# Selective-scan pipeline: decay ring reduced to three PSUM banks, double-buffered Pool scan states, and a new list of state indices weighted on GpSimd

A Trainium2 kernel in raw Bass, reviewed for correctness before it was run.

## The reference

~~~python
import numpy as np
import jax
import jax.numpy as jnp
def _softmax(x, axis=-1):
    return jax.nn.softmax(x, axis=axis)
def _gelu(x):
    return jax.nn.gelu(x, approximate=True)
def _silu(x):
    return jax.nn.silu(x)
def _sigmoid(x):
    return jax.nn.sigmoid(x)
def _layernorm(x, axis=-1, eps=1e-05):
    m = jnp.mean(x, axis=axis, keepdims=True)
    v = jnp.var(x, axis=axis, keepdims=True)
    return (x - m) / jnp.sqrt(v + eps)
def _scatter_add(tgt, idx, src, axis=0):
    return tgt.at[idx].add(src)
def _segment_sum(src, seg, n):
    return jax.ops.segment_sum(src, seg, n)
kernel_name = 'mk_xattn_ffn_d1_seqx_r8_34cb50'
def setup_inputs(seed: int=0):
    np.random.seed(seed)
    _w = jnp.asarray
    def _rec_inputs():
        import jax
        import jax.numpy as jnp
        _rk = jax.random.key(seed)
        x = 4.136e-05 + 0.9999 * jax.random.normal(jax.random.fold_in(_rk, 1), (4, 256, 256), jnp.float32)
        _lenS = 256 - jax.random.randint(jax.random.fold_in(_rk, 7), (4,), 0, max(1, 256 // 4) + 1, jnp.int32)
        _lenS2 = 256 - jax.random.randint(jax.random.fold_in(_rk, 8), (4,), 0, max(1, 256 // 4) + 1, jnp.int32)
        _ctx_1024P = jax.random.normal(jax.random.fold_in(_rk, 11), (4, 16, 128), jnp.float32)
        _ctx_1024c = jax.random.dirichlet(jax.random.fold_in(_rk, 511), 0.3 * jnp.ones((16,), jnp.float32), (4, 256))
        _ctx_1024t = jnp.einsum('bsk,bkd->bsd', _ctx_1024c, _ctx_1024P)
        _ctx_1024t = _ctx_1024t * jax.lax.rsqrt(jnp.mean(jnp.square(_ctx_1024t)) + 1e-12) * 0.953939
        ctx_1024 = -0.000292821 + 1.00034 * (_ctx_1024t + 0.3 * jax.random.normal(jax.random.fold_in(_rk, 611), (4, 256, 128), jnp.float32))
        return (x, ctx_1024)
    x, ctx_1024 = _rec_inputs()
    def _L0_xattn_setup():
        import jax, jax.numpy as jnp
        import numpy as np
        import math
        B, L, DM = (2, 256, 128)
        DS, DC, EXP = (16, 4, 2)
        DI = EXP * DM
        DR = math.ceil(DM / 16)
        DT_MIN, DT_MAX, DT_FLOOR = (0.001, 0.1, 0.0001)
        def _ssm_forward(hidden_states, z, in_proj_w, conv_w, conv_b, x_proj_w, dt_proj_w, dt_proj_b, A_log, D):
            b = hidden_states.shape[0]
            x = jnp.einsum('ed,bld->bel', in_proj_w, hidden_states)
            xp = jnp.pad(x, ((0, 0), (0, 0), (DC - 1, 0)))
            xc = jax.lax.conv_general_dilated(xp, conv_w[:, None, :], window_strides=(1,), padding='VALID', dimension_numbers=('NCH', 'OIH', 'NCH'), feature_group_count=DI)
            u = jax.nn.silu(xc + conv_b[None, :, None])
            x_dbl = jnp.einsum('ke,bel->bkl', x_proj_w, u)
            dt_lo = x_dbl[:, :DR]
            Bm = x_dbl[:, DR:DR + DS]
            Cm = x_dbl[:, DR + DS:]
            delta = jax.nn.softplus(jnp.einsum('er,brl->bel', dt_proj_w, dt_lo) + dt_proj_b[None, :, None])
            A = -jnp.exp(A_log)
            def step(state, xs):
                d_t, B_t, C_t, u_t = xs
                dA = jnp.exp(d_t[..., None] * A)
                state = state * dA + (d_t * u_t)[..., None] * B_t[:, None, :]
                y_t = jnp.einsum('ben,bn->be', state, C_t)
                return (state, y_t)
            xs = (jnp.moveaxis(delta, -1, 0), jnp.moveaxis(Bm, -1, 0), jnp.moveaxis(Cm, -1, 0), jnp.moveaxis(u, -1, 0))
            state0 = jnp.zeros((b, DI, DS), delta.dtype)
            _, ys = jax.lax.scan(step, state0, xs)
            y = jnp.moveaxis(ys, 0, -1)
            y = y + D[None, :, None] * u
            y = y * jax.nn.silu(z)
            return jnp.swapaxes(y, 1, 2)
        key = jax.random.key(seed)
        ks = jax.random.split(key, 8)
        hidden_states = jax.random.normal(ks[0], (B, L, DM), jnp.float32)
        z = jax.random.normal(ks[1], (B, DI, L), jnp.float32)
        in_proj_w = jax.random.normal(ks[2], (DI, DM), jnp.float32) * DM ** (-0.5)
        conv_w = jax.random.normal(ks[3], (DI, DC), jnp.float32) * DC ** (-0.5)
        conv_b = jnp.zeros((DI,), jnp.float32)
        x_proj_w = jax.random.normal(ks[4], (DR + 2 * DS, DI), jnp.float32) * DI ** (-0.5)
        dt_std = DR ** (-0.5)
        dt_proj_w = jax.random.uniform(ks[5], (DI, DR), jnp.float32, -dt_std, dt_std)
        dt = jnp.exp(jax.random.uniform(ks[6], (DI,), jnp.float32) * (math.log(DT_MAX) - math.log(DT_MIN)) + math.log(DT_MIN))
        dt = jnp.clip(dt, DT_FLOOR)
        dt_proj_b = dt + jnp.log(-jnp.expm1(-dt))
        A_log = jnp.log(jnp.broadcast_to(jnp.arange(1, DS + 1, dtype=jnp.float32), (DI, DS)))
        D = jnp.ones((DI,), jnp.float32)
        return dict(hidden_states=hidden_states, z=z, in_proj_w=in_proj_w, conv_w=conv_w, conv_b=conv_b, x_proj_w=x_proj_w, dt_proj_w=dt_proj_w, dt_proj_b=dt_proj_b, A_log=A_log, D=D)
    _L0_xattn_all = _L0_xattn_setup()
    _L0_xattn_in = {k: v for k, v in _L0_xattn_all.items() if k in ('in_proj_w', 'conv_w', 'conv_b', 'x_proj_w', 'dt_proj_w', 'dt_proj_b', 'A_log', 'D')}
    del _L0_xattn_all
    def _L0_ffn_setup():
        import jax, jax.numpy as jnp
        import numpy as np
        D_MODEL = 256
        HIDDEN = 4 * D_MODEL
        B, S = (2, 512)
        def bit_linear(x, w, b):
            gamma_x = jnp.clip(jnp.max(jnp.abs(x), axis=-1, keepdims=True), 1e-05, None)
            scale_x = 127.0 / gamma_x
            x_dq = jnp.clip(jnp.round(x * scale_x), -128.0, 127.0) / scale_x
            x_ste = x + jax.lax.stop_gradient(x_dq - x)
            gamma_w = jnp.clip(jnp.mean(jnp.abs(w)), 1e-05, None)
            w_dq = jnp.clip(jnp.round(w / gamma_w), -1.0, 1.0) * gamma_w
            w_ste = w + jax.lax.stop_gradient(w_dq - w)
            return jnp.einsum('bsd,hd->bsh', x_ste, w_ste) + b
        key = jax.random.key(seed)
        ks = jax.random.split(key, 7)
        std = 0.02
        return {'x': jax.random.normal(ks[0], (B, S, D_MODEL), dtype=jnp.float32), 'gate_w': jax.random.normal(ks[1], (HIDDEN, D_MODEL), dtype=jnp.float32) * std, 'gate_b': jnp.zeros((HIDDEN,), dtype=jnp.float32), 'val_w': jax.random.normal(ks[2], (HIDDEN, D_MODEL), dtype=jnp.float32) * std, 'val_b': jnp.zeros((HIDDEN,), dtype=jnp.float32), 'out_w': jax.random.normal(ks[3], (D_MODEL, HIDDEN), dtype=jnp.float32) * std, 'out_b': jnp.zeros((D_MODEL,), dtype=jnp.float32)}
    _L0_ffn_all = _L0_ffn_setup()
    _L0_ffn_in = {k: v for k, v in _L0_ffn_all.items() if k in ('gate_w', 'gate_b', 'val_w', 'val_b', 'out_w', 'out_b')}
    del _L0_ffn_all
    return {'x': x, 'ctx_1024': ctx_1024, 'L0_xattn_in_proj_w': _L0_xattn_in['in_proj_w'], 'L0_xattn_conv_w': _L0_xattn_in['conv_w'], 'L0_xattn_conv_b': _L0_xattn_in['conv_b'], 'L0_xattn_x_proj_w': _L0_xattn_in['x_proj_w'], 'L0_xattn_dt_proj_w': _L0_xattn_in['dt_proj_w'], 'L0_xattn_dt_proj_b': _L0_xattn_in['dt_proj_b'], 'L0_xattn_A_log': _L0_xattn_in['A_log'], 'L0_xattn_D': _L0_xattn_in['D'], 'L0_ffn_gate_w': _L0_ffn_in['gate_w'], 'L0_ffn_gate_b': _L0_ffn_in['gate_b'], 'L0_ffn_val_w': _L0_ffn_in['val_w'], 'L0_ffn_val_b': _L0_ffn_in['val_b'], 'L0_ffn_out_w': _L0_ffn_in['out_w'], 'L0_ffn_out_b': _L0_ffn_in['out_b']}
def reference(x, ctx_1024, L0_xattn_in_proj_w, L0_xattn_conv_w, L0_xattn_conv_b, L0_xattn_x_proj_w, L0_xattn_dt_proj_w, L0_xattn_dt_proj_b, L0_xattn_A_log, L0_xattn_D, L0_ffn_gate_w, L0_ffn_gate_b, L0_ffn_val_w, L0_ffn_val_b, L0_ffn_out_w, L0_ffn_out_b):
    import jax
    import jax.numpy as jnp
    def _L0_xattn_ref(hidden_states, z, in_proj_w, conv_w, conv_b, x_proj_w, dt_proj_w, dt_proj_b, A_log, D):
        import jax, jax.numpy as jnp
        import numpy as np
        import math
        B, L, DM = (2, 256, 128)
        DS, DC, EXP = (16, 4, 2)
        DI = EXP * DM
        DR = math.ceil(DM / 16)
        DT_MIN, DT_MAX, DT_FLOOR = (0.001, 0.1, 0.0001)
        def _ssm_forward(hidden_states, z, in_proj_w, conv_w, conv_b, x_proj_w, dt_proj_w, dt_proj_b, A_log, D):
            b = hidden_states.shape[0]
            x = jnp.einsum('ed,bld->bel', in_proj_w, hidden_states)
            xp = jnp.pad(x, ((0, 0), (0, 0), (DC - 1, 0)))
            xc = jax.lax.conv_general_dilated(xp, conv_w[:, None, :], window_strides=(1,), padding='VALID', dimension_numbers=('NCH', 'OIH', 'NCH'), feature_group_count=DI)
            u = jax.nn.silu(xc + conv_b[None, :, None])
            x_dbl = jnp.einsum('ke,bel->bkl', x_proj_w, u)
            dt_lo = x_dbl[:, :DR]
            Bm = x_dbl[:, DR:DR + DS]
            Cm = x_dbl[:, DR + DS:]
            delta = jax.nn.softplus(jnp.einsum('er,brl->bel', dt_proj_w, dt_lo) + dt_proj_b[None, :, None])
            A = -jnp.exp(A_log)
            def step(state, xs):
                d_t, B_t, C_t, u_t = xs
                dA = jnp.exp(d_t[..., None] * A)
                state = state * dA + (d_t * u_t)[..., None] * B_t[:, None, :]
                y_t = jnp.einsum('ben,bn->be', state, C_t)
                return (state, y_t)
            xs = (jnp.moveaxis(delta, -1, 0), jnp.moveaxis(Bm, -1, 0), jnp.moveaxis(Cm, -1, 0), jnp.moveaxis(u, -1, 0))
            state0 = jnp.zeros((b, DI, DS), delta.dtype)
            _, ys = jax.lax.scan(step, state0, xs)
            y = jnp.moveaxis(ys, 0, -1)
            y = y + D[None, :, None] * u
            y = y * jax.nn.silu(z)
            return jnp.swapaxes(y, 1, 2)
        return _ssm_forward(hidden_states, z, in_proj_w, conv_w, conv_b, x_proj_w, dt_proj_w, dt_proj_b, A_log, D)
    def _L0_ffn_ref(x, gate_w, gate_b, val_w, val_b, out_w, out_b):
        import jax, jax.numpy as jnp
        import numpy as np
        D_MODEL = 256
        HIDDEN = 4 * D_MODEL
        B, S = (2, 512)
        def bit_linear(x, w, b):
            gamma_x = jnp.clip(jnp.max(jnp.abs(x), axis=-1, keepdims=True), 1e-05, None)
            scale_x = 127.0 / gamma_x
            x_dq = jnp.clip(jnp.round(x * scale_x), -128.0, 127.0) / scale_x
            x_ste = x + jax.lax.stop_gradient(x_dq - x)
            gamma_w = jnp.clip(jnp.mean(jnp.abs(w)), 1e-05, None)
            w_dq = jnp.clip(jnp.round(w / gamma_w), -1.0, 1.0) * gamma_w
            w_ste = w + jax.lax.stop_gradient(w_dq - w)
            return jnp.einsum('bsd,hd->bsh', x_ste, w_ste) + b
        gate = jax.nn.silu(bit_linear(x, gate_w, gate_b))
        val = bit_linear(x, val_w, val_b)
        return bit_linear(gate * val, out_w, out_b)
    x = x + _L0_xattn_ref(ctx_1024, _layernorm(x, axis=-1), L0_xattn_in_proj_w, L0_xattn_conv_w, L0_xattn_conv_b, L0_xattn_x_proj_w, L0_xattn_dt_proj_w, L0_xattn_dt_proj_b, L0_xattn_A_log, L0_xattn_D)
    x = x + _L0_ffn_ref(_layernorm(x, axis=-1), L0_ffn_gate_w, L0_ffn_gate_b, L0_ffn_val_w, L0_ffn_val_b, L0_ffn_out_w, L0_ffn_out_b)
    return x
_drawn_inputs = setup_inputs
def setup_inputs(seed=0):
    import zlib
    import numpy as np
    out = dict(_drawn_inputs(seed))
    spreads = {'L0_xattn_conv_b': (0.0, 0.1),
     'L0_xattn_D': (1.0, 0.2),
     'L0_ffn_gate_b': (0.0, 0.8),
     'L0_ffn_val_b': (0.0, 0.8),
     'L0_ffn_out_b': (0.0, 0.1)}
    factors = {'L0_xattn_dt_proj_w': 6.254,
     'L0_ffn_gate_w': 4.974,
     'L0_ffn_val_w': 4.63,
     'L0_ffn_out_w': 4.227}
    for name, (base, spread) in spreads.items():
        noise = np.random.default_rng([zlib.crc32(name.encode()), seed]).standard_normal(out[name].shape)
        drawn = base * np.exp(spread * noise) if base else spread * noise
        out[name] = jnp.asarray(drawn.astype(out[name].dtype))
    for name, factor in factors.items():
        out[name] = (out[name] * factor).astype(out[name].dtype)
    return out
~~~

## The kernel before

This version passed the check below.

Parts that the change does not touch are left out, as marked.

~~~python
from contextlib import ExitStack
import concourse.bass as bass
from concourse import mybir
F32 = mybir.dt.float32
BF16 = mybir.dt.bfloat16
ALU = mybir.AluOpType
ACT = mybir.ActivationFunctionType
AX = mybir.AxisListType
P = 128
B, L, DM, DI = 4, 256, 128, 256
G, BG = 2, 2
EH, LB = DI // P, L // P
NS, DR, TAPS = 16, 8, 4
GT = BG * LB
W = BG * L
HID = 4 * DI
HT = HID // P
BANK = 512
CH = HID // BANK
MAGIC = 12582912.0
EPS = 1e-5
FLOOR = 1e-5
QMAX = 127.0
NDR = 4
NDP, NDS = 3, 2
ND = NDP + NDS
NB = 2
NBB = 3
NST = 3
NWS = 4
UNITS = NS * EH
CROW = P
PARTS = 3
VROW = 32
BROWS = VROW + PARTS * PARTS
PE_Z, ACT_Z = (10, 11, 34, 36), (37, 38)
PE_PROJ, ACT_U, ACT_PROJ = 11, 14, 14
PE_PRE, ACT_PRE = (13, 14), (16, 18)
POOL_SOFTPLUS = (10, 11, 12, 13)
DVE_SPLIT, DVE_DELTA = 14, 27
ACT_WSUM, PE_WSUM, DVE_WSUM = (0, 2, 6), 11, 14
ACT_ROUND = (19, 21, 26)
PE_ROWS = (21, 26, 27, 28, 30, 31)
ACT_ROWS = (25, 28, 31, 32, 33, 35)
DVE_CLIP = (32, 34, 39)
DVE_GATED, DVE_STATS, DVE_INPUT = 33, 35, 37
POOL_SKIP, POOL_X1, POOL_RSTD, POOL_X1B = 9, 18, 19, 21
ACT_RND, POOL_PARTS = 40, 20
PE_COLS, ACT_COLS = 38, 41
PE_GATE, ACT_GATE = (39, 44, 51, 53), (44, 47, 56, 58)
PE_VAL, DVE_VAL, DVE_VAL2 = (45, 48, 59, 60), (46, 48, 60, 62), (47, 49, 61, 62)
ACT_QUANT, PE_TURN, ACT_TURN = (52, 54, 65, 68), (49, 54, 65), (53, 61, 67)
PE_OUT, DVE_OUT = (50, 58, 67), (51, 60)
POOL_C = (17, 21, 24, 26, 28)
POOL_WAIT, SUM_WAIT = 3, 6
TURNS, WARM = (6, 6), (20, 3)
def on_pool(i):
    return i // EH in POOL_C
def rank(i):
    return sum(on_pool(k) == on_pool(i) for k in range(i))
def sums_at(j):
    return [i for i in range(max(0, j - SUM_WAIT), j)
            if 0 <= i < G * UNITS and j - (i - i % EH if on_pool(i) else i) == (SUM_WAIT if on_pool(i) else 2)]
SUMS = [i for j in range(G * UNITS + SUM_WAIT + 1) for i in sums_at(j)]
def work_tiles():
    first = ["inp", "ctx0", "conv0", "xin", "xproj", "dtw", "xc00", "conv1", "proj0", "pre00", "pre01", "ctx1"]
    scans = ["xc10", "xc11", "z0", "z1", "proj1", "wsum", "pre10", "pre11"]
    scans += [f"w{m}{k}" for m in "gvo" for k in range(4)] + ["z2", "z3"]
    def tile(g, t, *kinds):
        names = {"gate": [f"gate{g}{t}{c}" for c in range(CH)], "val": [f"val{g}{t}{c}" for c in range(CH)],
                 "turn": [f"gt{g}{t}{k}" for k in range(CH)], "out": [f"out{g}{t}"]}
        return sum((names[kind] for kind in kinds), [])
    scans += ["q00", "q01", "acol00"] + tile(0, 0, "gate") + tile(0, 1, "gate")
    scans += tile(0, 0, "val") + tile(0, 1, "val") + tile(0, 0, "turn", "out")
    scans += tile(0, 2, "gate") + tile(0, 3, "gate") + tile(0, 1, "turn", "out")
    scans += tile(0, 2, "val") + tile(0, 3, "val") + tile(0, 2, "turn", "out")
    last = ["q10"]
    for t in range(GT):
        last += tile(1, t, "gate")
        if t == 0:
            last += ["acol10"]
        if t > 1:
            last += tile(1, t - 2, "turn")
        last += tile(1, t, "val")
        if t > 1:
            last += tile(1, t - 2, "out")
        if t == 0:
            last += tile(0, GT - 1, "turn")
        if t == 1:
            last += ["q11", "acol11"] + tile(0, GT - 1, "out")
    for t in range(GT - 2, GT):
        last += tile(1, t, "turn", "out")
    tiles, used = {}, [0] * 8
    for names, banks in ((first, (0, 1, 2, 3)), (scans, (0, 1)), (last, (4, 5, 6, 7, 0, 1))):
# ... lines 95 to 99 left out
def block_program(nc, x, ctx, in_proj_w, conv_w, conv_b, x_proj_w, dt_proj_w, dt_proj_b, A_log, D,
                  gate_w, gate_b, val_w, val_b, out_w, out_b, out):
    TILE = work_tiles()
    stack = ExitStack()
    with stack:
        def sb(name, shape, dt=F32):
            return stack.enter_context(nc.sbuf_tensor(name, shape, dt))
        def pb(name, shape, dt=F32):
            return stack.enter_context(nc.psum_tensor(name, shape, dt))
        def sem(name):
            return stack.enter_context(nc.semaphore(name))
        ident = sb("ident", [P, P])
        ones = sb("ones", [P, P])
        pick = sb("pick", [CROW, NS], BF16)
        sel = sb("sel", [CROW, NS, P], BF16)
        ctx_in = sb("ctx_in", [P, B * LB, DM])
        x_in = sb("x_in", [P, B * LB, DI])
        inproj = sb("inproj", [P, EH, DM])
        convw = sb("convw", [P, EH, TAPS])
        convb = sb("convb", [P, EH])
        xproj = sb("xproj", [DR + 2 * NS, DI])
        dtw = sb("dtw", [P, EH, DR])
        dtb = sb("dtb", [P, EH])
        alog = sb("alog", [P, EH, NS])
        dskip = sb("dskip", [P, EH])
        wstage = sb("wstage", [P, 3, HT * DI])
        gw = wstage[:, 0].rearrange("p (t d) -> p t d", t=HT)
        vw = wstage[:, 1].rearrange("p (t d) -> p t d", t=HT)
        ow = wstage[:, 2].rearrange("p (t h) -> p t h", t=EH)
        bias_in = sb("bias_in", [P, 2, HID // P])
        obias = sb("obias", [P, DI])
        wtap = sb("wtap", [P, TAPS, EH, DM])
        wtapT = sb("wtapT", [P, TAPS, EH, P])
        inpT = sb("inpT", [P, P])
        ctxT = sb("ctxT", [P, G, BG, L + TAPS - 1])
        xpM = sb("xpM", [P, EH, CROW])
        dtwT = sb("dtwT", [DR, EH, P])
        u = sb("u", [P, G, EH, W])
        proj = sb("proj", [CROW, W])
        split_hi = sb("split_hi", [CROW, W], BF16)
        split_mid = sb("split_mid", [CROW, W], BF16)
        cparts = sb("cparts", [CROW, G, W], BF16)
        b_wide = sb("b_wide", [P, NBB, NB, W])
        pre = sb("pre", [P, 2, W])
        mag = sb("mag", [P, 2, W])
        lnw = sb("lnw", [P, 2, W])
        delta = sb("delta", [P, G, EH, W])
        du = sb("du", [P, G, EH, W])
        aneg = sb("aneg", [P, EH, NS])
        skip = sb("skip", [P, G, EH, W])
        drive = sb("drive", [P, NDR, EH, W])
        decay_sb = [sb(f"decay_sb{i}", [P, W]) for i in range(NDS)]
        state = sb("state", [P, NST, W])
        wstate = sb("wstate", [P, NWS, W])
        pool_state = sb("pool_state", [P, EH, W])
        pool_wstate = sb("pool_wstate", [P, EH, W])
        c_wide = sb("c_wide", [P, 2, W])
        stats = sb("stats", [P, B * LB, 6])
        mv = sb("mv", [P, B * LB, 2])
        nv = sb("nv", [P, 2, B * LB])
        xhat = sb("xhat", [P, B * LB, DI])
        szT = sb("szT", [P, G, GT, DI])
        wabs = sb("wabs", [P, 4])
        wgam = sb("wgam", [P, 4])
        wrec = sb("wrec", [P, 4])
        ternary = sb("ternary", [P, 3, HT * DI], BF16)
        gwT = ternary[:, 0].rearrange("p (d n) -> p d n", d=2)
        vwT = ternary[:, 1].rearrange("p (d n) -> p d n", d=2)
        owT = ternary[:, 2].rearrange("p (h d) -> p h d", h=HT)
        junk = ternary[:].rearrange("p m n -> p (m n)").bitcast(F32)[:, 0:HT * DI]
        bias_parts = sb("bias_parts", [P, PARTS, 2, HID // P], BF16)
        bias_rows = sb("bias_rows", [BROWS, HID], BF16)
        x1 = xhat[:, 0:GT]
        hn = xhat[:, GT:2 * GT]
        x1b = [ctx_in[:].rearrange("p c d -> p (c d)").rearrange("p (t d) -> p t d", t=GT), x_in[:, 0:GT]]
        gam = sb("gam", [P, 8, GT])
        tscale = sb("tscale", [P, 2, GT])
        ahi = sb("ahi", [P, 2, 2, GT], BF16)
        apart = sb("apart", [P, GT, 2 * VROW])
        acol = sb("acol", [BROWS, W], BF16)
        half = sb("half", [P, B * LB])
        qT = sb("qT", [P, 2, W], BF16)
        gv = wstage[:, 0:2].rearrange("p a b -> p (a b)").rearrange("p (t h) -> p t h", t=GT)
        gT = sb("gT", [P, 2, HT, P], BF16)
        fin = [wtap[:].rearrange("p k h e -> p (k h e)").rearrange("p (t d) -> p t d", t=GT), x_in[:, GT:2 * GT]]
        work = [pb(f"work{i}", [P, BANK]) for i in range(2)]
        decay_ps = [pb(f"decay{i}", [P, BANK]) for i in range(NDP)]
        decay = [decay_ps[0], decay_sb[0], decay_ps[1], decay_sb[1], decay_ps[2]]
        cwide = pb("cwide", [P, BANK])
        ysum = pb("ysum", [P, GT, DI])
        yflat = ysum[:].rearrange("p t e -> p (t e)")
        banks = [work[0][:], work[1][:], yflat[:, 0:BANK], yflat[:, BANK:2 * BANK],
                 *(d[:] for d in decay_ps), cwide[:]]
        bc_rows = nc.dram_tensor("bc_rows", (G * 2 * NS, W), F32, kind="Internal").ap()
        bias_split = nc.dram_tensor("bias_split", (2, PARTS, HID), BF16, kind="Internal").ap()
        s_first, s_projw, s_small = sem("in_proj_and_taps_loaded"), sem("projections_loaded"), sem("vectors_loaded")
        s_ctx = [sem(f"ctx_loaded{g}") for g in range(G)]
        s_x = [sem(f"x_loaded{g}") for g in range(G)]
        s_w = [sem(f"{m}_weights_loaded") for m in ("gate", "val", "out")]
        s_u01, s_conv = sem("first_u1_ready"), sem("conv_steps")
        s_bias, s_obias = sem("biases_loaded"), sem("out_bias_loaded")
        s_out = sem("out_stored")
        s_pool, s_dve, s_act = sem("pool_chain"), sem("dve_chain"), sem("act_chain")
        s_ident, s_const = sem("ident_ready"), sem("constants_ready")
        full = [sem(f"bank_full{i}") for i in range(8)]
        read = [sem(f"bank_read{i}") for i in range(8)]
        s_wtap = sem("wtap_ready")
        s_xhat = sem("xhat_ready")
        s_cparts = sem("cparts_ready")
        s_expln = sem("exp_and_ln_ready")
        s_du = sem("du_ready")
        s_skip = sem("skip_ready")
        s_decay = sem("decay_ready")
        s_forget = sem("first_decays_zero")
        s_sel = sem("selector_ready")
        s_bstored = sem("b_and_c_rows_stored")
        s_cload = [sem(f"c_loaded{i}") for i in range(2)]
        s_poolw = sem("pool_wstate_ready")
        s_bwide = [sem(f"b_loaded{i}") for i in range(NBB)]
        s_drive = sem("drive_ready")
        s_scan = sem("scan_done")
        s_cwide = sem("cwide_ready")
        s_wst = sem("wstate_ready")
        s_ysum = sem("ysum_steps")
        s_gated = sem("ysum_read")
        s_wabs, s_wrec, s_wmag, s_wclip = (sem(n) for n in ("wabs_ready", "wrec_ready", "wmag_ready", "wclip_ready"))
        s_split, s_splitst, s_brows = sem("bias_parts_ready"), sem("bias_parts_stored"), sem("bias_rows_loaded")
        s_var, s_rstd = sem("variance_ready"), sem("rstd_ready")
        s_soft = sem("softplus_steps")
        s_hn = sem("normalised_x1_ready")
        s_hscale = sem("hidden_scale_ready")
        s_x1, s_x1b = sem("x1_ready"), sem("x1b_ready")
        s_apart, s_q, s_deq = sem("apart_ready"), sem("q_ready"), sem("dequant_ready")
# ... lines 233 to 247 left out
        def wait_weighed(eng, i):
            if on_pool(i):
                eng.wait_ge(s_poolw, rank(i) // EH + 1)
            else:
                eng.wait_ge(s_wst, rank(i) + 1)
        def wait_summed(eng, i):
            eng.wait_ge(s_ysum, SUMS.index(i) + 1)
        def last_of_rank(i, k):
            same = [n for n in range(i) if on_pool(n) == on_pool(i)]
            return same[-k] if len(same) >= k else None
        def wait_u(eng, g, eh):
            if (g, eh) == (0, 1):
                eng.wait_ge(s_u01, 1)
            else:
                wait_read(eng, f"xc{g}{eh}")
        def acol_columns(g, k):
            return slice(0, W) if g == 0 else slice(k * W // 2, (k + 1) * W // 2)
        @block.sync
        def _(sp):
            ctx_v = ctx.rearrange("b (c p) d -> p (b c) d", p=P)
            x_v = x.rearrange("b (c p) d -> p (b c) d", p=P)
            def load(dst, src, done):
                with nc.allow_non_contiguous_dma(reason="a few hundred numbers"):
                    sp.dma_start(dst, src).then_inc(done, 16)
            def load_group(dst, src, g, done):
                sp.dma_start(dst[:, g * GT:(g + 1) * GT], src[:, g * GT:(g + 1) * GT]).then_inc(done[g], 16)
            sp.dma_start(inproj[:], in_proj_w.rearrange("(h p) d -> p h d", p=P)).then_inc(s_first, 16)
            load(convw[:], conv_w.rearrange("(h p) k -> p h k", p=P), s_first)
# ... lines 276 to 288 left out
            sp.dma_start(vw, val_w.rearrange("(t p) d -> p t d", p=P)).then_inc(s_w[1], 16)
            sp.dma_start(obias[:], out_b.rearrange("(a n) -> a n", a=1).to_broadcast([P, DI])).then_inc(s_obias, 16)
            def spread_biases():
                sp.wait_ge(s_split, 1)
# ... lines 293 to 301 left out
            for g in range(G):
# ... lines 303 to 305 left out
                for c in range(g * NS // NB, (g + 1) * NS // NB):
# ... lines 307 to 311 left out
                    first = g * NS + c * NB
                    rows = bc_rows[first:first + NB].rearrange("(a n) w -> a n w", a=1).to_broadcast([P, NB, W])
                    sp.dma_start(b_wide[:, c % NBB], rows).then_inc(s_bwide[c % NBB], 16)
                    for m in range(c * NB, (c + 1) * NB):
                        if m in POOL_C:
                            k = POOL_C.index(m)
                            if k > 1:
                                sp.wait_ge(s_poolw, k - 1)
                            rows = bc_rows[(g + 1) * NS + m:(g + 1) * NS + m + 1].to_broadcast([P, W])
                            sp.dma_start(c_wide[:, k % 2], rows).then_inc(s_cload[k % 2], 16)
            out_v = out.rearrange("b (c p) d -> p (b c) d", p=P)
            for g in range(G):
# ... lines 324 to 326 left out
            sp.wait_ge(s_out, 16 * G * GT)
        @block.gpsimd
        def _(pool):
            done = [0]
            def link(ins):
                done[0] += 1
                ins.then_inc(s_pool, 1)
                pool.wait_ge(s_pool, done[0])
            link(nc.gpsimd.memset(ident[:], 0.0))
            nc.gpsimd.affine_select(out=ident[:], in_=ident[:], compare_op=ALU.not_equal, fill=1.0, base=0,
                                    pattern=[[-1, P]], channel_multiplier=1).then_inc(s_ident, 1)
            nc.gpsimd.memset(xpM[:], 0.0)
            nc.gpsimd.memset(ctxT[:, :, :, 0:TAPS - 1], 0.0)
            link(nc.gpsimd.memset(pick[:], 0.0))
            for j in range(1, 4):
                link(nc.gpsimd.affine_select(out=pick[:], in_=pick[:], compare_op=ALU.not_equal, fill=1.0,
                                             base=-32 * j - NS, pattern=[[-1, NS]], channel_multiplier=1))
            nc.gpsimd.memset(ones[:], 1.0)
            nc.gpsimd.memset(apart[:], 0.0)
            nc.gpsimd.memset(half[:], -0.5)
            nc.gpsimd.memset(cparts[:], 0.0).then_inc(s_const, 1)
            def skip_terms(g):
                for eh in range(EH):
                    wait_u(pool, g, eh)
                    nc.gpsimd.tensor_scalar(skip[:, g, eh], u[:, g, eh], dskip[:, eh:eh + 1], 1.0,
                                            ALU.mult, ALU.mult).then_inc(s_skip, 1)
            def rstd(k):
                t0, t1 = ((0, B * LB), (0, GT), (0, LB), (LB, GT))[k]
                pool.wait_ge(s_var, k + 1)
                link(nc.gpsimd.tensor_scalar(nv[:, 0, t0:t1], mv[:, t0:t1, 1], 1.0, EPS, ALU.mult, ALU.add))
                nc.gpsimd.tensor_tensor(nv[:, 1, t0:t1], nv[:, 0, t0:t1], half[:, t0:t1], ALU.pow).then_inc(s_rstd, 1)
            def split_biases():
                pool.wait_ge(s_bias, 32)
                for j in range(PARTS):
                    copy = nc.gpsimd.tensor_copy(bias_parts[:, j], bias_in[:])
                    if j == PARTS - 1:
                        copy.then_inc(s_split, 1)
                    else:
                        link(copy)
                        link(nc.gpsimd.tensor_tensor(bias_in[:], bias_in[:], bias_parts[:, j], ALU.subtract))
            def softplus(k):
                t = du[:, 1]
                if k == 0:
                    pool.wait_ge(s_expln, 2 * EH * G)
                    nc.gpsimd.tensor_scalar(t, mag[:], 1.0, 1.0, ALU.mult, ALU.add).then_inc(s_soft, 1)
                else:
                    pool.wait_ge(s_soft, k)
                    if k == 1:
                        ins = nc.gpsimd.tensor_scalar(t, t, 1.0, -1.0, ALU.mult, ALU.add)
                    elif k == 2:
                        ins = nc.gpsimd.tensor_tensor(t, t, mag[:], ALU.subtract)
                    else:
                        ins = nc.gpsimd.tensor_tensor(t, pre[:], t, ALU.subtract)
                    ins.then_inc(s_soft, 1)
            rstd(0)
            pool.wait_ge(s_small, 16 * 4)
            skip_terms(0)
            split_biases()
            def scan_drive(m):
                if m == NS:
                    pool.wait_ge(s_du, EH * G)
                c = m // NB
                pool.wait_ge(s_bwide[c % NBB], 16 * (c // NBB + 1))
                if m >= NDR:
                    pool.wait_ge(s_scan, EH * (m - NDR + 1))
                rows = b_wide[:, c % NBB, m % NB]
                if m == 0:
                    for eh in range(EH):
                        pool.wait_ge(s_du, eh + 1)
                        nc.gpsimd.tensor_tensor(drive[:, 0, eh], du[:, 0, eh], rows, ALU.mult).then_inc(s_drive, 1)
                else:
                    nc.gpsimd.tensor_tensor(drive[:, m % NDR], du[:, m // NS],
                                            rows.unsqueeze(1).to_broadcast([P, EH, W]), ALU.mult).then_inc(s_drive, 1)
            def weigh(m):
                k = POOL_C.index(m)
                pool.wait_ge(s_scan, EH * (m + 1))
                pool.wait_ge(s_cload[k % 2], 16 * (k // 2 + 1))
                if k:
                    wait_summed(pool, EH * POOL_C[k - 1] + EH - 1)
                nc.gpsimd.tensor_tensor(pool_wstate[:], pool_state[:], c_wide[:, k % 2].unsqueeze(1).to_broadcast([P, EH, W]),
                                        ALU.mult).then_inc(s_poolw, 1)
            def add_x(g):
                pool.wait_ge(s_gated, g + 1)
                n = GT if g == 0 else LB
                v = x1[:, 0:n].rearrange("p t e -> p (t e)")
                nc.gpsimd.tensor_tensor(v, v, x_in[:, g * GT:g * GT + n].rearrange("p t e -> p (t e)"),
                                        ALU.add).then_inc(s_half[0] if g else s_x1, 1)
            def ffn_scale_parts(g, k):
                ts = slice(acol_columns(g, k).start // P, acol_columns(g, k).stop // P)
                n = ts.stop - ts.start
                if g:
                    wait_read(pool, "acol00")
                pool.wait_ge(s_tok, g + k + 1)
                for m in range(2):
                    last = nc.gpsimd.tensor_scalar(gam[:, 2 + m, ts], gam[:, 0, ts], wgam[:, m:m + 1], 1.0 / QMAX,
                                                   ALU.mult, ALU.mult)
                last.then_inc(s_deq, 1)
                for m in range(2):
                    last = nc.gpsimd.tensor_scalar(tscale[:, m, ts], gam[:, 1, ts], wrec[:, m:m + 1], 1.0,
                                                   ALU.mult, ALU.mult)
                link(last)
                col = apart[:].rearrange("p t (m r) -> p m t r", m=2)
                for i in range(PARTS):
                    part = (tscale if i == PARTS - 1 else ahi[:, i])[:, :, ts]
                    if i < PARTS - 1:
                        link(nc.gpsimd.tensor_copy(part, tscale[:, :, ts]))
                    for m in range(2):
                        last = nc.gpsimd.tensor_copy(col[:, m, ts, PARTS * i:PARTS * (i + 1)],
                                                     part[:, m].unsqueeze(2).to_broadcast([P, n, PARTS]))
                    if i < PARTS - 1:
                        link(nc.gpsimd.tensor_tensor(tscale[:, :, ts], tscale[:, :, ts], part, ALU.subtract))
                last.then_inc(s_apart, 1)
            def residual(g):
                if g == 0:
                    pool.wait_ge(s_x1, 1)
                else:
                    for h in range(BG):
                        pool.wait_ge(s_half[h], 1)
                if g == 0:
                    pool.wait_ge(s_obias, 16)
                for t in range(GT):
                    last = nc.gpsimd.tensor_tensor(x1b[g][:, t], x1[:, t], obias[:], ALU.add)
                last.then_inc(s_x1b, 1)
            for g in range(G):
                for n in range(NS):
                    scan_drive(g * NS + n)
                    m = g * NS + n
                    if m - POOL_WAIT in POOL_C:
                        weigh(m - POOL_WAIT)
                    if m == POOL_SKIP:
# ... lines 457 to 474 left out
        def _(act):
# ... lines 476 to 495 left out
            release(nc.scalar.activation(dtwT[:], t[0:DR, 0:EH * P].rearrange("p (h e) -> p h e", h=EH), ACT.Copy), "dtw")
            nc.scalar.activation(sel[:], pick[:].unsqueeze(2).to_broadcast([CROW, NS, P]),
                                 ACT.Copy).then_inc(s_sel, 1)
            def channels(g):
# ... lines 500 to 522 left out
            def decays(i):
# ... lines 524 to 527 left out
                if i == 0:
                    act.wait_ge(s_forget, 1)
                if i >= ND:
                    act.wait_ge(s_scan, i - ND + 1)
                v = decay[i % ND][:].rearrange("p (b l) -> p b l", b=BG)
                d = delta[:, g, eh].rearrange("p (b l) -> p b l", b=BG)
                nc.scalar.activation(v[:, :, 1:L], d[:, :, 1:L], ACT.Exp,
# ... lines 535 to 545 left out
            def weight_rows(m, k):
                name = f"w{'gvo'[m]}{k}"
                t = wait_full(act, name)
                if m < 2:
                    dst = (gwT, vwT)[m][:, k // 2, (k % 2) * BANK:(k % 2 + 1) * BANK]
                else:
                    dst = owT[:, 2 * k:2 * k + 2].rearrange("p h d -> p (h d)")
                release(nc.scalar.activation(dst, t[:], ACT.Copy, bias=-MAGIC), name)
            def ffn_half(g, k):
                t = wait_full(act, f"q{g}{k}")
# ... lines 556 to 566 left out
            def ffn_gate(g, t, func):
                act.wait_ge(s_deq, 1 + (g and 1 + t // LB))
                for c in range(CH):
                    name = f"gate{g}{t}{c}"
                    bank = wait_full(act, name)
                    release(nc.scalar.activation(gv[:, t, c * BANK:(c + 1) * BANK], bank[:], func,
                                                 scale=gam[:, 2, t:t + 1]), name)
            def late_silu(g, t):
# ... lines 575 to 577 left out
            def ffn_quantise(g, t):
                act.wait_ge(s_hscale, GT * g + t + 1)
                for c in range(CH):
                    v = gv[:, t, c * BANK:(c + 1) * BANK]
                    nc.scalar.activation(v, v, ACT.Copy, bias=MAGIC, scale=gam[:, 6, t:t + 1]).then_inc(s_gq, 1)
            def ffn_hidden(g, t):
# ... lines 584 to 600 left out
            for i in range(ACT_QUANT[-1] + 1):
# ... lines 602 to 632 left out
                if i in ACT_GATE:
                    t = ACT_GATE.index(i)
                    if t % 2 == 0:
                        ffn_gate(0, t, ACT.Copy)
                    else:
                        if t == 1:
                            wait_read(act, "z2")
# ... lines 640 to 667 left out
        def _(dve):
# ... lines 669 to 673 left out
            def variance(src, t0, t1):
# ... lines 675 to 679 left out
                last.then_inc(s_var, 1)
            def normalise(dst, src, t0, t1, done):
                for t in range(t0, t1):
                    nc.vector.tensor_scalar(dst[:, t], src[:, t], mv[:, t, 0:1], nv[:, 1, t:t + 1],
                                            ALU.subtract, ALU.mult).then_inc(done, 1)
            for t in decay:
                last = nc.vector.memset(t[:].rearrange("p (b l) -> p b l", b=BG)[:, :, 0:1], 0.0)
            last.then_inc(s_forget, 1)
# ... lines 688 to 697 left out
            context(0)
            scale_taps(1)
            t = wait_full(dve, "xin").rearrange("p (b l) -> p b l", b=BG)
            v = u[:, 0, 1].rearrange("p (b l) -> p b l", b=BG)
            nc.vector.tensor_scalar(v, t, convw[:, 1, TAPS - 1:TAPS], None, ALU.mult).then_inc(s_conv, 1)
            for s in range(1, TAPS):
                dve.wait_ge(s_conv, s)
                last = nc.vector.scalar_tensor_tensor(v[:, :, s:], t[:, :, :L - s],
                                                      convw[:, 1, TAPS - 1 - s:TAPS - s], v[:, :, s:],
                                                      ALU.mult, ALU.add)
                if s < TAPS - 1:
                    last.then_inc(s_conv, 1)
            release(last, "xin")
            def split_c(g):
                wait_read(dve, f"proj{g}")
                dve.wait_ge(s_const, 1)
                link(nc.vector.tensor_copy(split_hi[:], proj[:]))
                nc.vector.tensor_copy(cparts[32:64, g], split_hi[32:64])
                link(nc.vector.tensor_tensor(proj[64:CROW], proj[64:CROW], split_hi[64:CROW], ALU.subtract))
                link(nc.vector.tensor_copy(split_mid[64:CROW], proj[64:CROW]))
                nc.vector.tensor_copy(cparts[64:96, g], split_mid[64:96])
                link(nc.vector.tensor_tensor(proj[96:CROW], proj[96:CROW], split_mid[96:CROW], ALU.subtract))
                nc.vector.tensor_copy(cparts[96:CROW, g], proj[96:CROW]).then_inc(s_cparts, 1)
            def deltas(g, eh):
                t = du[:, g, eh]
                dve.wait_ge(s_expln, 2 * (EH * g + eh) + 1)
                link(nc.vector.tensor_scalar(t, mag[:, eh], 1.0, -1.0, ALU.add, ALU.add))
                link(nc.vector.tensor_tensor(t, t, mag[:, eh], ALU.subtract))
                wait_read(dve, f"pre{g}{eh}")
                link(nc.vector.tensor_tensor(t, pre[:, eh], t, ALU.subtract))
                dve.wait_ge(s_expln, 2 * (EH * g + eh) + 2)
                link(nc.vector.tensor_tensor(delta[:, g, eh], t, lnw[:, eh], ALU.add))
                nc.vector.tensor_tensor(t, delta[:, g, eh], u[:, g, eh], ALU.mult).then_inc(s_du, 1)
            def deltas_rest():
                dve.wait_ge(s_soft, len(POOL_SOFTPLUS))
                link(nc.vector.tensor_tensor(delta[:, 1], du[:, 1], lnw[:], ALU.add))
                nc.vector.tensor_tensor(du[:, 1], delta[:, 1], u[:, 1], ALU.mult).then_inc(s_du, EH)
            def scan(i):
                dve.wait_ge(s_decay, i + 1)
                dve.wait_ge(s_drive, i + 1 if i < EH else i // EH + 2)
                last = last_of_rank(i, EH if on_pool(i) else NST)
                if last is not None:
                    wait_weighed(dve, last)
                dst = pool_state[:, i % EH] if on_pool(i) else state[:, rank(i) % NST]
                nc.vector.tensor_tensor_scan(dst, decay[i % ND][:], drive[:, i // EH % NDR, i % EH], 0.0,
                                             ALU.mult, ALU.add).then_inc(s_scan, 1)
            def weigh(i):
                dve.wait_ge(s_scan, i + 1)
                dve.wait_ge(s_cwide, rank(i) // EH + 1)
                last = last_of_rank(i, NWS)
                if last is not None:
                    wait_summed(dve, last)
                nc.vector.tensor_tensor(wstate[:, rank(i) % NWS], state[:, rank(i) % NST], cwide[:],
                                        ALU.mult).then_inc(s_wst, 1)
            def gate_and_add(g):
                dve.wait_ge(s_ysum, UNITS * (g + 1))
                if g == 0:
                    for b in range(BG):
                        wait_read(dve, f"z{b}")
                else:
                    dve.wait_ge(s_z1, 1)
                flat = lambda v: v.rearrange("p t e -> p (t e)")
                if g == 0:
                    nc.vector.tensor_tensor(flat(x1), flat(ysum[:]), flat(szT[:, g]), ALU.mult).then_inc(s_gated, 1)
                    return
                dve.wait_ge(s_x1b, g)
                halves = [slice(b * LB, (b + 1) * LB) for b in range(BG)]
                for b in halves:
                    nc.vector.tensor_tensor(flat(x1[:, b]), flat(ysum[:, b]), flat(szT[:, g, b]),
                                            ALU.mult).then_inc(s_gated, 1)
                b = halves[1]
                dve.wait_ge(s_gated, g + 2)
                nc.vector.tensor_tensor(flat(x1[:, b]), flat(x1[:, b]), flat(x_in[:, g * GT:][:, b]),
                                        ALU.add).then_inc(s_half[1], 1)
            def weight_scales():
                t = wait_full(dve, "wsum")
                release(nc.vector.tensor_scalar(wgam[:, 0:3], t[:, 0:3], 1.0 / (DI * HID), FLOOR, ALU.mult, ALU.max),
                        "wsum")
                wait_read(dve, "wsum")
                nc.vector.reciprocal(wrec[:, 0:3], wgam[:, 0:3]).then_inc(s_wrec, 1)
            def clip_weights(m):
                for k in range(4):
                    wait_read(dve, f"w{'gvo'[m]}{k}")
                v = ternary[:, m]
                nc.vector.tensor_scalar(v, v, 1.0, -1.0, ALU.min, ALU.max).then_inc(s_wclip, 1)
            def scales(row, src, t0, t1, done=None):
# ... lines 784 to 786 left out
                if done is None:
                    link(last)
                else:
                    last.then_inc(done, 1)
            def ffn_input(g, t0, t1, step):
                wait_read(dve, "q01" if g else "z3")
                dve.wait_ge(s_rstd, step + 1)
                normalise(hn, x1, t0, t1, s_hn)
# ... lines 795 to 798 left out
            def ffn_value(g, t, c):
# ... lines 800 to 803 left out
                if g == 0 and t % 2 == 0:
                    dve.wait_ge(s_silu, t // 2 + 1)
                v = gv[:, t, c * BANK:(c + 1) * BANK]
                release(nc.vector.scalar_tensor_tensor(v, bank[:], gam[:, 3, t:t + 1], v, ALU.mult, ALU.mult), name)
            def ffn_scale(g, t):
# ... lines 809 to 826 left out
            for i in range(G * UNITS):
                scan(i)
                if i and not on_pool(i - 1):
                    weigh(i - 1)
                if i == 0:
# ... lines 832 to 876 left out
        def _(pe):
# ... lines 878 to 885 left out
            def fill(ins, name):
                ins.then_inc(full[TILE[name][0]], 1)
            def turn(dst, src, **flags):
                return nc.tensor.matmul(dst, lhsT=src, rhs=ident[0:src.shape[0], 0:src.shape[0]], start=True,
                                        stop=True, is_transpose=True, **flags)
            def context(g):
# ... lines 892 to 904 left out
            def idle_turns(k):
                for _ in range(k):
                    turn(cwide[:, 0:P], ident[:])
            pe.wait_ge(s_ident, 1)
            idle_turns(TURNS[0])
# ... lines 910 to 975 left out
            def spread_c(m):
                if m % NS == 0:
                    pe.wait_ge(s_cparts, m // NS + 1)
                if m == 0:
                    pe.wait_ge(s_sel, 1)
                else:
                    wait_weighed(pe, last_of_rank(EH * m, 1))
                nc.tensor.matmul(cwide[:], lhsT=sel[:, m % NS], rhs=cparts[:, m // NS], start=True,
                                 stop=True).then_inc(s_cwide, 1)
            def sum_step(i):
                g, j = divmod(i, UNITS)
                wait_weighed(pe, i)
                add_to_y(pool_wstate[:, i % EH] if on_pool(i) else wstate[:, rank(i) % NWS], g, j % EH, False).then_inc(s_ysum, 1)
            def scan_step(i):
                if i % EH == 0 and 0 < i < G * UNITS and not on_pool(i):
                    spread_c(i // EH)
                if i == UNITS + 2:
# ... lines 993 to 999 left out
            def weight_rows(m, k):
# ... lines 1001 to 1003 left out
                for b in range(4):
                    if m < 2:
                        src = (gw, vw)[m][:, (k % 2) * 4 + b, (k // 2) * P:(k // 2 + 1) * P]
                    else:
                        src = ow[:, b % 2, (2 * k + b // 2) * P:(2 * k + b // 2 + 1) * P]
                    last = turn(t[:, b * P:(b + 1) * P], src)
# ... lines 1010 to 1027 left out
            def ffn_operands(kind, c):
                row0 = 0 if kind == "gate" else VROW
                return (gwT if kind == "gate" else vwT, slice(row0, row0 + PARTS * PARTS),
                        slice(c * BANK, (c + 1) * BANK))
            def ffn_activations(g, t, c, kind):
                bank = work_tile(f"{kind}{g}{t}{c}")
# ... lines 1034 to 1079 left out
            def warm(k):
                for _ in range(k):
                    nc.tensor.matmul(cwide[:], lhsT=sel[:, 0], rhs=cparts[:, 1], start=True, stop=True)
            pe.wait_ge(s_const, 1)
            wait_read(pe, "conv0")
# ... lines 1085 to 1128 left out
            for t in range(GT):
# ... lines 1130 to 1146 left out
                if t == 1:
                    ffn_half(1, 1)
                    ffn_scales(1, 1)
                    ffn_output(0, GT - 1)
                else:
                    ffn_output(1, t - 2)
            for t in range(GT - 2, GT):
                ffn_turn(1, t)
                ffn_output(1, t)
_INS = ["x", "ctx_1024", "L0_xattn_in_proj_w", "L0_xattn_conv_w", "L0_xattn_conv_b", "L0_xattn_x_proj_w",
        "L0_xattn_dt_proj_w", "L0_xattn_dt_proj_b", "L0_xattn_A_log", "L0_xattn_D", "L0_ffn_gate_w",
        "L0_ffn_gate_b", "L0_ffn_val_w", "L0_ffn_val_b", "L0_ffn_out_w", "L0_ffn_out_b"]
def kernel(**inputs):
# ... lines 1160 to 1164 left out
    for name in _INS:
        a = np.ascontiguousarray(inputs[name])
        arrays[f"in_{name}"] = a
        args.append(nc.dram_tensor(f"in_{name}", a.shape, mybir.dt.from_np(a.dtype), kind="ExternalInput").ap())
    args.append(nc.dram_tensor("out_0", (B, L, DI), F32, kind="ExternalOutput").ap())
# ... lines 1170 to 1173 left out
~~~

## The change

The change moves more of the multiplication of scan states by C from VectorE to GpSimd. `POOL_C` grows from five state indices to ten and now covers both batch groups. `pool_state` gets `NPS = 2` slots, so VectorE can scan the next Pool-owned pair while GpSimd still weighs the previous one. The two SBUF decay buffers are dropped to pay for the extra slot, leaving a ring of `ND = 3` decay tiles that all live in PSUM.

~~~diff
--- before.py
+++ after.py
@@ -21,10 +21,10 @@
 EPS = 1e-5
 FLOOR = 1e-5
 QMAX = 127.0
 NDR = 4
-NDP, NDS = 3, 2
-ND = NDP + NDS
+ND = 3
+NPS = 2
 NB = 2
 NBB = 3
 NST = 3
 NWS = 4
@@ -50,9 +50,9 @@
 PE_GATE, ACT_GATE = (39, 44, 51, 53), (44, 47, 56, 58)
 PE_VAL, DVE_VAL, DVE_VAL2 = (45, 48, 59, 60), (46, 48, 60, 62), (47, 49, 61, 62)
 ACT_QUANT, PE_TURN, ACT_TURN = (52, 54, 65, 68), (49, 54, 65), (53, 61, 67)
 PE_OUT, DVE_OUT = (50, 58, 67), (51, 60)
-POOL_C = (17, 21, 24, 26, 28)
+POOL_C = (2, 5, 8, 15, 18, 20, 22, 24, 26, 28)
 POOL_WAIT, SUM_WAIT = 3, 6
 TURNS, WARM = (6, 6), (20, 3)
 def on_pool(i):
     return i // EH in POOL_C
@@ -147,12 +147,11 @@
         du = sb("du", [P, G, EH, W])
         aneg = sb("aneg", [P, EH, NS])
         skip = sb("skip", [P, G, EH, W])
         drive = sb("drive", [P, NDR, EH, W])
-        decay_sb = [sb(f"decay_sb{i}", [P, W]) for i in range(NDS)]
         state = sb("state", [P, NST, W])
         wstate = sb("wstate", [P, NWS, W])
-        pool_state = sb("pool_state", [P, EH, W])
+        pool_state = sb("pool_state", [P, NPS, EH, W])
         pool_wstate = sb("pool_wstate", [P, EH, W])
         c_wide = sb("c_wide", [P, 2, W])
         stats = sb("stats", [P, B * LB, 6])
         mv = sb("mv", [P, B * LB, 2])
@@ -182,15 +181,14 @@
         gv = wstage[:, 0:2].rearrange("p a b -> p (a b)").rearrange("p (t h) -> p t h", t=GT)
         gT = sb("gT", [P, 2, HT, P], BF16)
         fin = [wtap[:].rearrange("p k h e -> p (k h e)").rearrange("p (t d) -> p t d", t=GT), x_in[:, GT:2 * GT]]
         work = [pb(f"work{i}", [P, BANK]) for i in range(2)]
-        decay_ps = [pb(f"decay{i}", [P, BANK]) for i in range(NDP)]
-        decay = [decay_ps[0], decay_sb[0], decay_ps[1], decay_sb[1], decay_ps[2]]
+        decay = [pb(f"decay{i}", [P, BANK]) for i in range(ND)]
         cwide = pb("cwide", [P, BANK])
         ysum = pb("ysum", [P, GT, DI])
         yflat = ysum[:].rearrange("p t e -> p (t e)")
         banks = [work[0][:], work[1][:], yflat[:, 0:BANK], yflat[:, BANK:2 * BANK],
-                 *(d[:] for d in decay_ps), cwide[:]]
+                 *(d[:] for d in decay), cwide[:]]
         bc_rows = nc.dram_tensor("bc_rows", (G * 2 * NS, W), F32, kind="Internal").ap()
         bias_split = nc.dram_tensor("bias_split", (2, PARTS, HID), BF16, kind="Internal").ap()
         s_first, s_projw, s_small = sem("in_proj_and_taps_loaded"), sem("projections_loaded"), sem("vectors_loaded")
         s_ctx = [sem(f"ctx_loaded{g}") for g in range(G)]
@@ -402,9 +400,9 @@
                 pool.wait_ge(s_scan, EH * (m + 1))
                 pool.wait_ge(s_cload[k % 2], 16 * (k // 2 + 1))
                 if k:
                     wait_summed(pool, EH * POOL_C[k - 1] + EH - 1)
-                nc.gpsimd.tensor_tensor(pool_wstate[:], pool_state[:], c_wide[:, k % 2].unsqueeze(1).to_broadcast([P, EH, W]),
+                nc.gpsimd.tensor_tensor(pool_wstate[:], pool_state[:, k % NPS], c_wide[:, k % 2].unsqueeze(1).to_broadcast([P, EH, W]),
                                         ALU.mult).then_inc(s_poolw, 1)
             def add_x(g):
                 pool.wait_ge(s_gated, g + 1)
                 n = GT if g == 0 else LB
@@ -734,12 +732,12 @@
                 nc.vector.tensor_tensor(du[:, 1], delta[:, 1], u[:, 1], ALU.mult).then_inc(s_du, EH)
             def scan(i):
                 dve.wait_ge(s_decay, i + 1)
                 dve.wait_ge(s_drive, i + 1 if i < EH else i // EH + 2)
-                last = last_of_rank(i, EH if on_pool(i) else NST)
+                last = last_of_rank(i, EH * NPS if on_pool(i) else NST)
                 if last is not None:
                     wait_weighed(dve, last)
-                dst = pool_state[:, i % EH] if on_pool(i) else state[:, rank(i) % NST]
+                dst = pool_state[:, rank(i) // EH % NPS, i % EH] if on_pool(i) else state[:, rank(i) % NST]
                 nc.vector.tensor_tensor_scan(dst, decay[i % ND][:], drive[:, i // EH % NDR, i % EH], 0.0,
                                              ALU.mult, ALU.add).then_inc(s_scan, 1)
             def weigh(i):
                 dve.wait_ge(s_scan, i + 1)
~~~

## The check

The check is the build for the chip, then a run in the instruction-level simulator with its race detector on. The run must end, and the outputs must be finite and agree with the reference within bounds. The ways it can end:

A. it passes
B. a data race: two accesses to the same memory (SBUF, PSUM or DRAM) that nothing orders, a PSUM bank conflict among them
C. a semaphore race: a wait that different increments can meet, or an increment or clear that is not ordered with a wait and can change what the wait sees
D. deadlock or hang: instructions wait on each other for ever, whether the build finds the cycle, the simulator stops, or the run times out
E. NaN or inf turns up in an output or on the way
F. wrong values: finite, but they differ from the reference by more than the check allows
G. a read of memory that was never written or still holds another tile's data, or an access out of bounds
H. the build refuses the kernel: no space, an operand or instruction that the hardware rules do not allow, or a check of the builder such as low-precision accumulation
I. the chip stops the program with an error

## The review, before the run

**Decay ring.** ScalarE writes `decay[i % ND]` after `act.wait_ge(s_scan, i - ND + 1)`, and VectorE reads it after `s_decay >= i + 1`. With ND = 3 the reuse is still ordered. The zero columns are set for all of `decay` before `s_forget`. The tiles occupy the same banks 4 to 6, so `banks` keeps eight entries.

The shorter ring makes ScalarE's side jobs wait for later scans:
- ACT step 14 needs 12 scans while PE waits at step 11 for u of group 1. Scan 11 does not need PE past step 8, so this is safe.
- ACT steps 31, 32 and 33 need 29, 30 and 31 scans while PE waits at 28, 30 and 31 for weight-row banks. All of these scans are reachable.

**Pool states.** VectorE writes slot `rank(i) // EH % NPS` and GpSimd reads `k % NPS`. Both are the pair's ordinal in `POOL_C`. Reuse waits on `last_of_rank(i, EH * NPS)`, the same half two pairs earlier. Safe.

**c_wide.** The load for k > 1 waits `s_poolw >= k - 1`, so weigh k-2 has finished with that slot and has consumed its `s_cload` count. The row index `(g + 1) * NS + m` is right for group 0 too, given the layout of `bc_rows`. The group-0 store is in lines not shown, but it sits in a loop over g. For m = 20, SP waits for weigh(15), which runs at Pool step 18 and of B needs only an earlier chunk. No cycle there.

**SBUF.** Two 2 KiB decay tiles leave and one 4 KiB state slot arrives, so usage is unchanged.

**Sums into ysum across the group boundary.** This place deserves the least trust. The old list began at 17, so every unit of group 0 was summed at `j = i + 2`, the last one (31) at j = 33. The schedule relies on that: `DVE_GATED` is 33 and PE has a branch at `i == UNITS + 2`, which is 34.

The new list contains m = 15, the last state of group 0, units 30 and 31. For Pool units `sums_at` uses `SUM_WAIT = 6` counted from the even unit, so both are summed at j = 36. The other new group-0 entries, 2, 5 and 8, are summed at j = 10, 16 and 22, well inside the group.

Counts at the boundary:
- Through PE step 33 the sums cover units 0 to 29, so `s_ysum` reaches 30.
- At VectorE step 33, if `DVE_GATED` places `gate_and_add(0)` as its name says, `dve.wait_ge(s_ysum, UNITS * (g + 1))` asks for 32.
- PE enters `scan_step(34)` and calls `spread_c(17)`, because 17 is no longer a Pool index. That executes `wait_weighed(pe, last_of_rank(34, 1))`, which is unit 33.
- Unit 33 is weighed by VectorE at step 34, after the gate.

VectorE therefore waits for the sums of units 30 and 31 at PE step 36, while PE at step 34 waits for VectorE step 34. GpSimd can finish `weigh(15)` at its step 18, since that needs only 32 scans, its loaded row of C and the sum of unit 17 at j = 22. That product is never consumed. GpSimd then presumably stops in `add_x(0)` on `s_gated`, and ScalarE stops once the decay ring is full.

The branch at `UNITS + 2` presumably waits for `s_gated` before group 1 reuses `ysum`, which would close a second cycle of the same kind. Were the gate later and the branch without that wait, units 32 and 33 would be summed before 30 and 31. Without that wait, the count of 32 would then be met by the wrong units, giving a race or wrong sums. With the gate at 33 the stop comes first.

**Numerics.** Each product is the same elementwise multiply on another engine. Not a concern.

Chances: A 3%, B 2%, C 1%, D 90%, E 0.5%, F 1.5%, G 1%, H 1%, I 0%.

Forecast: D

## The result

The version deadlocked.

~~~text
DeadlockException: Deadlock detected!
simulate(): machine quiescent with 20 timeline(s) still parked — deadlock:
  core 0 I-1160: parked on SemWait { wait: SyncWait { sync_type: semaphore, id: 156, ant_name: Some("ysum_steps"), wait_mode: sem_ge_imm, wait_value: Some(32), wait_reg: None }, receive_overhead_ns: 11 }
  core 0 I-118: parked on SemWait { wait: SyncWait { sync_type: semaphore, id: 148, ant_name: Some("pool_wstate_ready"), wait_mode: sem_ge_imm, wait_value: Some(5), wait_reg: None }, receive_overhead_ns: 0 }
  core 0 I-1983: parked on DeviceAcquire { device: Engine { engine: PE, component: WAIT_STAGE }, role: OTHER, parts: DeviceParts { mask: 65535, mode: 0 } }
  core 0 I-1983: parked on SemWait { wait: SyncWait { sync_type: semaphore, id: 155, ant_name: Some("wstate_ready"), wait_mode: sem_ge_imm, wait_value: Some(26), wait_reg: None }, receive_overhead_ns: 29 }
  core 0 I-1985: parked on DeviceAcquire { device: Engine { engine: PE, component: WAIT_STAGE }, role: OTHER, parts: DeviceParts { mask: 65535, mode: 0 } }
  core 0 I-281: parked on SemWait { wait: SyncWait { sync_type: semaphore, id: 157, ant_name: Some("ysum_read"), wait_mode: sem_ge_imm, wait_value: Some(1), wait_reg: None }, receive_overhead_ns: 35 }
  core 0 I-283: parked on DeviceAcquire { device: Engine { engine: Pool, component: WAIT_STAGE }, role: OTHER, parts: DeviceParts { mask: 65535, mode: 0 } }
  core 0 I-621: parked on SemWait { wait: SyncWait { sync_type: semaphore, id: 153, ant_name: Some("scan_done"), wait_mode: sem_ge_imm, wait_value: Some(35), wait_reg: None }, receive_overhead_ns: 8 }
  core 0 I-623: parked on DeviceAcquire { device: Engine { engine: Activation, component: WAIT_STAGE }, role: OTHER, parts: DeviceParts { mask: 65535, mode: 0 } }
  core 0 I-625: parked on DeviceAcquire { device: Engine { engine: Activation, component: WAIT_STAGE }, role: OTHER, parts: DeviceParts { mask: 65535, mode: 0 } }
  core 0 I-627: parked on DeviceAcquire { device: Engine { engine: Activation, component: WAIT_STAGE }, role: OTHER, parts: DeviceParts { mask: 65535, mode: 0 } }
  core 0 I-629: parked on DeviceAcquire { device: Engine { engine: Activation, component: WAIT_STAGE }, role: OTHER, parts: DeviceParts { mask: 65535, mode: 0 } }
  core 0 I-631: parked on DeviceAcquire { device: Engine { engine: Activation, component: WAIT_STAGE }, role: OTHER, parts: DeviceParts { mask: 65535, mode: 0 } }
  core 0 I-633: parked on DeviceAcquire { device: Engine { engine: Activation, component: WAIT_STAGE }, role: OTHER, parts: DeviceParts { mask: 65535, mode: 0 } }
[cut]
~~~

## The repair

A later version passed the same check. Against the failing version:

~~~diff
--- before.py
+++ after.py
@@ -45,19 +45,19 @@
 DVE_CLIP = (32, 34, 39)
 DVE_GATED, DVE_STATS, DVE_INPUT = 33, 35, 37
 POOL_SKIP, POOL_X1, POOL_RSTD, POOL_X1B = 9, 18, 19, 21
 ACT_RND, POOL_PARTS = 40, 20
 PE_COLS, ACT_COLS = 38, 41
 PE_GATE, ACT_GATE = (39, 44, 51, 53), (44, 47, 56, 58)
 PE_VAL, DVE_VAL, DVE_VAL2 = (45, 48, 59, 60), (46, 48, 60, 62), (47, 49, 61, 62)
 ACT_QUANT, PE_TURN, ACT_TURN = (52, 54, 65, 68), (49, 54, 65), (53, 61, 67)
 PE_OUT, DVE_OUT = (50, 58, 67), (51, 60)
-POOL_C = (2, 5, 8, 15, 18, 20, 22, 24, 26, 28)
+POOL_C = (2, 5, 8, 13, 17, 19, 21, 24, 26, 28)
 POOL_WAIT, SUM_WAIT = 3, 6
 TURNS, WARM = (6, 6), (20, 3)
 def on_pool(i):
     return i // EH in POOL_C
 def rank(i):
     return sum(on_pool(k) == on_pool(i) for k in range(i))
 def sums_at(j):
     return [i for i in range(max(0, j - SUM_WAIT), j)
             if 0 <= i < G * UNITS and j - (i - i % EH if on_pool(i) else i) == (SUM_WAIT if on_pool(i) else 2)]
~~~

## Why

**The fault.** `POOL_C = (2, 5, 8, 15, 18, 20, 22, 24, 26, 28)` puts state 15, the last state of group 0, on GpSimd. In `sums_at`, a unit weighed by VectorE is summed on PE at step `i + 2`. Both units of a Pool pair are summed `SUM_WAIT = 6` steps after the even one. Units 30 and 31 therefore move from steps 32 and 33 to step 36.

The schedule around `ysum` did not move with them. `gate_and_add(0)` waits `dve.wait_ge(s_ysum, UNITS * (g + 1))`, which is 32.

**Code order on each engine.**
- VectorE: `scan(33)`, `weigh(32)`, the gate, and only then trip 34 with `scan(34)` and `weigh(33)`.
- PE: step 31 sums unit 29, and steps 32 and 33 sum nothing. Step 34 begins with `spread_c(17)`, because 17 left the list. The sums of units 30 and 31 come at step 36.

Through PE step 33 the count is 30. PE step 34 executes `wait_weighed(pe, last_of_rank(EH * m, 1))` for unit 33. Group 0 has 12 states off GpSimd, so 24 ranks. Unit 32 has rank 24 and unit 33 rank 25, so the wait is `s_wst >= 26`. That increment lies after the gate on VectorE. The gate needs sums that lie after this wait on PE. Neither engine can move.

**The message agrees.**
- `ysum_steps` at 32 is the gate.
- `wstate_ready` at 26 is PE. `sum_step(33)` would ask for the same value, but only at step 35.
- `scan_done` at 35 is ScalarE in `decays(37)`, from `i - ND + 1`. `decays(36)` had already passed 34, so scan 33 was done and scan 34 was not. This fixes VectorE between the two, although the line that places the gate is left out.
- `ysum_read` at 1 fits `add_x(0)` on GpSimd.
- `pool_wstate_ready` at 5 is SP at k = 6, state 22. The wait for 4 at state 20 had passed, so `weigh(15)` had finished. The product existed, and PE never reached the sums that consume it.

**The repair.** Only 15 → 13 is needed by this count. Units 26 and 27 are then summed at step 32. Units 28 and 29 go at 30 and 31, and units 30 and 31, back on VectorE, at 32 and 33. All 32 sums come before anything PE does at step 34.

What those sums need also precedes the gate: `weigh(31)` is in VectorE trip 32, and `weigh(13)` is at GpSimd step 16. This is a cure, since the sums the gate counts are now issued ahead of PE's wait for `weigh(33)`. A Pool state of group 0 is summed by PE step 33 if `EH * m + SUM_WAIT <= 33`, which makes 13 the largest such state.

The moves 18 → 17, 20 → 19 and 22 → 21 are not needed for it. Putting 17 back does remove `spread_c(17)` from step 34. With 15 kept, however, `sum_step(33)` at step 35 would still wait for `weigh(33)` before step 36. With 13 in place, `spread_c(17)` would wait only for a trip that the gate no longer blocks. Neither half was run alone. The repair leaves `ND`, `NPS` and the `pool_state` indexing as they were, so the shorter decay ring was not the cause.

**Not settled.** The body of `if i == UNITS + 2:` is left out. It may hold a second wait of the same kind. The list of parked timelines is cut.

## On a chip

A chip would hang too: the cycle is made of semaphore waits in the program order of VectorE and PE and does not depend on timing. The Trainium skill's page "Debugging Trainium Hangs" names an unsatisfiable set of semaphore waits as a usual cause of kernel-level hangs; no chip run is shown.

## The review in hindsight

The review was right in letter and mechanism. What decided it was working out `sums_at` for each new group-0 entry and comparing with the group boundary: "so both are summed at j = 36", against a gate at step 33 that "asks for 32". It then found the closing edge, `spread_c(17)` waiting for unit 33, which VectorE weighs only after the gate. The run shows these two waits with the values 32 and 26.

Its guess that GpSimd would stop in `add_x(0)` fits the parked `ysum_read` wait, and its claim that `weigh(15)` could finish fits the parked value 5. The position of the gate was taken from the name `DVE_GATED` and marked as such. The parked `scan_done` value later supported it. No real flaw shows. The second cycle at `UNITS + 2` was rightly left as a presumption.

## What to carry to other kernels

When work moves to an engine whose result is consumed later, recompute the step at which each moved item is consumed and compare it with every fixed step that waits for the total. Look hardest at the last items before a phase boundary, since a delay that is harmless mid-phase can push them past the wait that closes the phase. Removing an entry from such a list matters as well: it gives work and its waits back to the other path, as 17 did with `spread_c(17)`. Write the two engines' programs side by side around the boundary and see whether each waits for something the other does only afterwards.
